# A change to a kernel

A Trainium2 kernel in Tile for eight cores. Each change is traced through the code before it is run; then its result is given, and at the end why.

## The inputs

From the reference program:

~~~python
kernel_name = 'mk_audio_tower_d1_tok_audfeat2048_r4_b63ad5'
~~~

The reference program's inputs, by name, type and shape, before any split over the cores:

~~~text
x: bfloat16 [128, 375, 64]
L0_tok_W: bfloat16 [1024, 512]
L0_tok_b: bfloat16 [512]
L0_tok_g1: bfloat16 [1024]
L0_tok_b1: bfloat16 [1024]
L0_tok_g2: bfloat16 [512]
L0_tok_b2: bfloat16 [512]
L0_attn_Wq: bfloat16 [512, 16, 128]
L0_attn_Wk: bfloat16 [512, 4, 128]
L0_attn_Wv: bfloat16 [512, 4, 128]
L0_attn_Wo: bfloat16 [2048, 512]
L0_ffn_gate_w: bfloat16 [512, 8]
L0_ffn_w1: bfloat16 [8, 512, 448]
L0_ffn_w2: bfloat16 [8, 448, 512]
L0_ffn_w3: bfloat16 [8, 512, 448]
L0_ffn_sw1: bfloat16 [512, 448]
L0_ffn_sw2: bfloat16 [448, 512]
L0_ffn_sw3: bfloat16 [512, 448]
L0_ffn_expert_bias: bfloat16 [8]
~~~

## The kernel

This version passes the check below.

~~~python
from contextlib import ExitStack
from concourse import mybir
import concourse.bass as bass
from concourse.masks import make_identity
from concourse.replica_groups import get_cc_xor_peer_info
F32 = mybir.dt.float32
F32R = mybir.dt.float32r
I32 = mybir.dt.int32
ET = mybir.EngineType
BF = mybir.dt.bfloat16
ACT = mybir.ActivationFunctionType
ALU = mybir.AluOpType
AX = mybir.AxisListType
NB = 16
NP = 23
NT = NB * NP
TS = [(0, 128), (128, 128), (256, 112)]
H, G, D = 16, 4, 128
E, HID = 8, 448
KB = 1024
EW = 3584 + 2048
def input_shard_spec():
    return {"x": (("core_a", "core_b", "hbm"), None, None)}
def kernel(tc, ins, outs):
    nc = tc.nc
    out = outs[0]
    x = ins["x"]
    with tc.sbuf_pool(name="wexp", bufs=1) as o1, tc.sbuf_pool(name="ovB", bufs=1) as ob, \
         tc.sbuf_pool(name="ovC", bufs=1) as oc, \
         tc.sbuf_pool(name="wts", bufs=1) as wp, tc.sbuf_pool(name="act", bufs=1) as ap, \
         tc.sbuf_pool(name="tmp", bufs=2) as tp:
        nc.scalar.preload_act_table_set("natural_log_exp_and_others")
        ident = wp.tile([128, 128], BF, name="ident")
        make_identity(nc, ident[:])
        xt = [o1.tile([128, 1024], BF, name=f"xt{i}", offset=2 * KB * i) for i in range(3)]
        wtok = o1.tile([128, 8, 512], BF, name="wtok", offset=6 * KB)
        wr = o1.tile([128, 8, 512], F32R, name="wr", offset=14 * KB)
        xT = o1.tile([128, 8, NT], F32R, name="xT", offset=30 * KB)
        def load_x(q, i, row, b0, nb, p0, np_):
            src = x[b0:b0 + nb, p0 * 16:(p0 + np_) * 16, :].rearrange("b (p i) f -> b p (i f)", i=16)
            dst = xt[i][row:row + nb * np_, :]
            if nb == 1:
                q.dma_start(out=dst, in_=src[0])
            else:
                q.dma_start(out=dst.rearrange("(b p) f -> b p f", p=np_), in_=src)
        vecs = wp.tile([16, 128], BF, name="vecs")
        brow = wp.tile([1, 512], BF, name="brow")
        pieces = []
        for b in range(NB):
            t0 = b * NP
            while t0 < (b + 1) * NP:
                i = t0 // 128
                t1 = min((b + 1) * NP, (i + 1) * 128)
                pieces.append((i, t0 - i * 128, b, 1, t0 - b * NP, t1 - t0))
                t0 = t1
        nc.sync.dma_start(out=vecs[0:8, :], in_=ins["L0_tok_g1"].rearrange("(k p) -> k p", p=128))
        nc.scalar.dma_start(out=vecs[8:16, :], in_=ins["L0_tok_b1"].rearrange("(k p) -> k p", p=128))
        wsrc = ins["L0_tok_W"].rearrange("(k p) h -> p k h", p=128)
        qs = [nc.sync, nc.scalar]
        for j in range(4):
            load_x(qs[j % 2], *pieces[j])
        for j in range(4, 12):
            load_x(nc.gpsimd, *pieces[j])
        for j in range(4):
            qs[j % 2].dma_start(out=wtok[:, 2 * j:2 * j + 2, :], in_=wsrc[:, 2 * j:2 * j + 2, :])
        for j in range(12, len(pieces)):
            load_x(qs[j % 2], *pieces[j])
        nc.scalar.dma_start(out=brow[:], in_=ins["L0_tok_b"].rearrange("(o h) -> o h", o=1))
        bc = o1.tile([128, 2, 512], BF, name="bc", offset=42 * KB)
        for j, nm in enumerate(["L0_tok_g2", "L0_tok_b2"]):
            nc.gpsimd.dma_start(out=bc[:, j, :], in_=ins[nm][:].partition_broadcast(128))
        ebias = wp.tile([128, 8], BF, name="ebias")
        nc.gpsimd.dma_start(out=ebias[:], in_=ins["L0_ffn_expert_bias"][:].partition_broadcast(128))
        wk = ob.tile([128, 4, 512], BF, name="wk", offset=0)
        nc.sync.dma_start(out=wk[:], in_=ins["L0_attn_Wk"].rearrange("(k p) h d -> p k (h d)", p=128))
        wv = ob.tile([128, 4, 512], BF, name="wv", offset=4 * KB)
        nc.sync.dma_start(out=wv[:], in_=ins["L0_attn_Wv"].rearrange("(k p) h d -> p k (h d)", p=128))
        wq = [oc.tile([128, 4, 512], BF, name=f"wq{g}", offset=4 * g * KB) for g in range(G)]
        qsrc = ins["L0_attn_Wq"].rearrange("(k p) h d -> p k (h d)", p=128)
        for g in range(G):
            nc.sync.dma_start(out=wq[g][:], in_=qsrc[:, :, g * 512:(g + 1) * 512])
        wo = [ob.tile([128, 4, 512], BF, name=f"wo{g}", offset=(8 + 4 * g) * KB) for g in range(G)]
        osrc = ins["L0_attn_Wo"].rearrange("(h p) c -> p h c", p=128)
        for g in range(G):
            nc.sync.dma_start(out=wo[g][:], in_=osrc[:, 4 * g:4 * g + 4, :])
        wg = wp.tile([128, 4, 8], BF, name="wg")
        nc.sync.dma_start(out=wg[:], in_=ins["L0_ffn_gate_w"].rearrange("(k p) e -> p k e", p=128))
        def load_ffn(t, s1, s3, s2):
            a = t[:, 0:3584].rearrange("p (k c) -> p k c", k=4)
            c = t[:, 3584:EW].rearrange("p (k c) -> p k c", k=4)
            s1 = s1.rearrange("(k p) h -> p k h", p=128)
            s3 = s3.rearrange("(k p) h -> p k h", p=128)
            nc.sync.dma_start(out=a[:, :, 0:384], in_=s1[:, :, 0:384])
            nc.sync.dma_start(out=a[:, :, 512:896], in_=s3[:, :, 0:384])
            nc.sync.dma_start(out=a[:, :, 384:448], in_=s3[:, :, 384:448])
            nc.sync.dma_start(out=a[:, :, 448:512], in_=s1[:, :, 384:448])
            nc.sync.dma_start(out=c[:, 0:3, :], in_=s2[0:384, :].rearrange("(k p) c -> p k c", p=128))
            nc.sync.dma_start(out=c[0:64, 3, :], in_=s2[384:448, :])
        wsh = wp.tile([128, EW], BF, name="wsh")
        load_ffn(wsh[:], ins["L0_ffn_sw1"], ins["L0_ffn_sw3"], ins["L0_ffn_sw2"])
        identF = wp.tile([128, 128], F32, name="identF")
        nc.vector.tensor_copy(identF[:], ident[:])
        ones = wp.tile([128, 128], BF, name="ones")
        nc.vector.memset(ones[:], 1.0)
        eps6 = wp.tile([128, 1], F32, name="eps6")
        nc.vector.memset(eps6[:], 1e-6)
        eps5 = wp.tile([128, 1], F32, name="eps5")
        nc.vector.memset(eps5[:], 1e-5)
        lnsc = wp.tile([128, 1], F32, name="lnsc")
        nc.vector.memset(lnsc[:], -0.5 * 4.852030263919617)
        iota8 = wp.tile([128, 3, 8], F32, name="iota8")
        nc.gpsimd.iota(iota8[:], pattern=[[0, 3], [1, 8]], base=0, channel_multiplier=0,
                       allow_small_or_imprecise_dtypes=True)
        wgr = wp.tile([128, 4, 8], F32R, name="wgr")
        tri = wp.tile([128, 128], BF, name="tri")
        nc.gpsimd.memset(tri[:], 1.0)
        nc.gpsimd.affine_select(tri[:], tri[:], pattern=[[1, 128]], compare_op=ALU.is_gt, fill=0.0, base=0,
                                channel_multiplier=-1)
        ones8 = wp.tile([128, 8], F32, name="ones8")
        nc.vector.memset(ones8[:], 1.0)
        slotid = wp.tile([128, 6], F32, name="slotid")
        nc.gpsimd.iota(slotid[:], pattern=[[128, 6]], base=0, channel_multiplier=1, allow_small_or_imprecise_dtypes=True)
        rsel = wp.tile([2, 2, 128], F32, name="rsel")
        nc.vector.tensor_copy(rsel[:], identF[0:2, 0:2].unsqueeze(2).to_broadcast([2, 2, 128]))
        def rstd_of(var, eps, P, nm):
            r = tp.tile([128, 1], F32, name="rs_" + nm, tag="rstd", bufs=6)
            nc.scalar.activation(r[:P], var, ACT.Ln, bias=eps[:P])
            nc.scalar.activation(r[:P], r[:P], ACT.Exp, scale=-0.5)
            return r
        def stats(src_chunks, P):
            nch = len(src_chunks)
            st = tp.tile([128, nch, 6], F32, name="st", tag=f"st{nch}", bufs=3)
            for j, s in enumerate(src_chunks):
                nc.vector.bn_stats(st[:P, j, :], s)
            mv = tp.tile([128, 2], F32, name="mv", tag="mv", bufs=6)
            nc.vector.bn_aggr(mv[:P], st[:P])
            return mv
        def neg_mean_rstd(mv, r, P):
            nb = tp.tile([128, 1], F32, name="nb", tag="nb", bufs=4)
            nc.vector.tensor_scalar(nb[:P], mv[:P, 0:1], r[:P], -1.0, ALU.mult, ALU.mult)
            return nb
        h1 = [ap.tile([128, 512], F32, name=f"h1_{i}") for i in range(3)]
        OC = 16 * KB
        xqT = oc.tile([128, 4, NT], BF, name="xqT", offset=OC)
        xqP = oc.tile([128, 4, NB, 32], BF, name="xqP", offset=OC + 3 * KB)
        kT = oc.tile([128, G, NT], BF, name="kT", offset=OC + 7 * KB)
        vt = oc.tile([128, 4, 512], BF, name="vt", offset=OC + 10 * KB)
        PB = 55 * KB
        oT = oc.tile([128, H, NT], BF, name="oT", offset=OC + 14 * KB)
        nc.gpsimd.memset(xqP[:], 0.0)
        gb = wp.tile([128, 16], F32, name="gb")
        gbr = wp.tile([128, 8, 2], F32R, name="gbr")
        pick1 = wp.tile([1, 2], BF, name="pick1")
        nc.vector.memset(pick1[:], 0.0)
        nc.vector.memset(pick1[:, 1:2], 1.0)
        cs = o1.tile([2, 512], F32R, name="cs", offset=47 * KB)
        with tc.psum_pool(name="ps1", bufs=1) as pp:
            mstack = ExitStack()
            mstack.enter_context(tc.manual_schedule(engines={ET.PE, ET.DVE, ET.Activation}))
            warm = o1.tile([128, 512], BF, name="warm", offset=60 * KB)
            nc.vector.memset(warm[:], 0.0)
            pwm = pp.tile([128, 512], F32, name="pwm", tag="mm", bufs=3)
            for j in range(10):
                nc.tensor.matmul(pwm[:], warm[:, 0:128], warm[:], start=True, stop=True)
            pv_ = pp.tile([128, 16], BF, name="pvec", tag="sm", bufs=2)
            nc.tensor.transpose(pv_[:], vecs[:], ident[0:16, 0:16])
            nc.vector.tensor_copy(gb[:], pv_[:])
            nc.vector.tensor_copy(gbr[:], pv_[:].rearrange("p (t k) -> p k t", t=2))
            mx_, ep_ = {}, {}
            def emit_xt(i):
                t0, P = TS[i]
                for q in range(2):
                    ptr = pp.tile([128, 4, 128], BF, name="ptr", tag="tr", bufs=2)
                    for k in range(4):
                        nc.tensor.transpose(ptr[:, k, :P], xt[i][:P, (4 * q + k) * 128:(4 * q + k + 1) * 128], ident[:P, :P])
                    for k in range(4):
                        kk = 4 * q + k
                        if k % 2:
                            nc.scalar.activation(xT[:, kk, t0:t0 + P], ptr[:, k, :P], ACT.Copy, scale=gb[:, kk:kk + 1])
                        else:
                            nc.vector.tensor_scalar_mul(xT[:, kk, t0:t0 + P], ptr[:, k, :P], gb[:, kk:kk + 1])
            def emit_stats(i):
                t0, P = TS[i]
                mv = stats([xt[i][:P, 0:512], xt[i][:P, 512:1024]], P)
                ms = tp.tile([128, 2], F32, name="ms", tag="ms", bufs=3)
                nc.vector.tensor_scalar_mul(ms[:P, 0:1], mv[:P, 0:1], -1.0)
                nc.scalar.activation(ms[:P, 1:2], mv[:P, 1:2], ACT.Ln, bias=eps6[:P])
                nc.scalar.activation(ms[:P, 1:2], ms[:P, 1:2], ACT.Exp, scale=0.5)
                epb = tp.tile([128, 1], F32, name="epb", tag="epb", bufs=3)
                nc.vector.tensor_scalar(epb[:P], mv[:P, 1:2], 1e-6, 1e-6, ALU.add, ALU.mult)
                ep_[i] = epb
                mx_[i] = ms
            def emit_al(i):
                t0, P = TS[i]
                pm = pp.tile([2, 128], F32, name="pm", tag="sm", bufs=2)
                nc.tensor.transpose(pm[:, :P], mx_[i][:P, :], identF[:P, :P])
                al = tp.tile([2, 128], F32R, name="al", tag="al", bufs=3)
                nc.vector.tensor_copy(al[:, :P], pm[:, :P])
                mx_[i] = al
            def conv(k):
                if k % 2:
                    nc.scalar.copy(wr[:, k, :], wtok[:, k, :])
                else:
                    nc.vector.tensor_copy(wr[:, k, :], wtok[:, k, :])
            pcs = pp.tile([2, 512], F32, name="pcs", tag="cs", bufs=1)
            pw = [pp.tile([128, 512], F32, name=f"ps{i}", tag="mm", bufs=3) for i in range(3)]
            def mm_tok(i, k):
                t0, P = TS[i]
                nc.tensor.matmul(pw[i][:P], xT[:, k, t0:t0 + P], wr[:, k, :], start=(k == 0), stop=False)
            def aug(i):
                t0, P = TS[i]
                nc.tensor.matmul(pw[i][:P], mx_[i][:, :P], cs[:], start=False, stop=True)
            emit_xt(0)
            for k in range(4):
                conv(k)
            emit_xt(1)
            for k in range(4, 8):
                conv(k)
            for k in range(8):
                nc.tensor.matmul(pcs[:], gbr[:, k, :], wr[:, k, :], start=(k == 0), stop=False)
                mm_tok(0, k)
            nc.tensor.matmul(pcs[:], pick1[:], brow[:], start=False, stop=True)
            emit_stats(0)
            emit_xt(2)
            nc.scalar.copy(cs[:], pcs[:])
            emit_al(0)
            for k in range(2):
                mm_tok(1, k)
            aug(0)
            emit_stats(1)
            emit_al(1)
            for k in range(2, 8):
                mm_tok(1, k)
            aug(1)
            emit_stats(2)
            emit_al(2)
            for k in range(8):
                mm_tok(2, k)
            aug(2)
            mvs, rr, xqs = {}, {}, {}
            def st_a(i):
                t0, P = TS[i]
                mv = stats([pw[i][:P]], P)
                r = tp.tile([128, 1], F32, name="rs_b", tag="rstd", bufs=6)
                nc.scalar.activation(r[:P], mv[:P, 1:2], ACT.Ln, bias=ep_[i][:P])
                nc.scalar.activation(r[:P], r[:P], ACT.Exp, scale=-0.5)
                mvs[i], rr[i] = mv, r
            def st_b(i):
                t0, P = TS[i]
                hh = o1.tile([128, 512], F32, name=f"hh{i}", offset=(51 + 2 * i) * KB)
                nc.vector.scalar_tensor_tensor(hh[:P], pw[i][:P], mvs[i][:P, 0:1], bc[:P, 0, :], ALU.subtract, ALU.mult)
                nc.vector.scalar_tensor_tensor(h1[i][:P], hh[:P], rr[i][:P], bc[:P, 1, :], ALU.mult, ALU.add)
                mv = stats([h1[i][:P]], P)
                rr[i] = rstd_of(mv[:P, 1:2], eps5, P, "c")
                mvs[i] = mv
            def st_n(i):
                t0, P = TS[i]
                xq = o1.tile([128, 512], BF, name=f"xq{i}", offset=(57 + i) * KB)
                nc.vector.tensor_scalar(xq[:P], h1[i][:P], mvs[i][:P, 0:1], rr[i][:P], ALU.subtract, ALU.mult)
                pt2 = pp.tile([128, 4, 128], BF, name="pt2", tag="tr", bufs=2)
                for k in range(4):
                    nc.tensor.transpose(pt2[:, k, :P], xq[:P, k * 128:(k + 1) * 128], ident[:P, :P])
                nc.scalar.copy(xqT[:, :, t0:t0 + P], pt2[:, :, :P])
            st_a(0)
            st_b(0)
            st_a(1)
            st_n(0)
            st_b(1)
            st_a(2)
            st_n(1)
            st_b(2)
            st_n(2)
            mstack.close()
        h2 = h1
        xfT = oc.tile([128, 4, NT], BF, name="xfT", offset=0)
        xfB = oc.tile([128, 3, 512], BF, name="xfB", offset=9 * KB)
        xfR = oc.tile([128, 4, NT], F32R, name="xfR", offset=3 * KB)
        with tc.psum_pool(name="ps2", bufs=1) as pp:
            def mm_bank():
                return pp.tile([128, 512], F32, name="mmb", tag="mm", bufs=4)
            nc.vector.tensor_copy(xqP[:, :, :, 0:NP], xqT[:].rearrange("p k (b t) -> p k b t", t=NP))
            ks, pks_ = [], []
            for g in range(G):
                pk = mm_bank()
                pks_.append(pk)
                for k in range(4):
                    nc.tensor.matmul(pk[:, :256], wk[:, k, g * 128:(g + 1) * 128], xqT[:, k, :256],
                                     start=(k == 0), stop=(k == 3))
            for g in range(G):
                pk = pks_[g]
                for k in range(4):
                    nc.tensor.matmul(pk[:, 256:NT], wk[:, k, g * 128:(g + 1) * 128], xqT[:, k, 256:NT],
                                     start=(k == 0), stop=(k == 3))
                kr = o1.tile([128, NT], BF, name=f"kr{g}", offset=60 * KB + g * 736)
                nc.vector.tensor_copy(kr[:], pk[:, :NT])
                ksq = o1.tile([128, NT], BF, name=f"ksq{g}", offset=63 * KB + g * 736)
                nc.scalar.activation(ksq[:], pk[:, :NT], ACT.Square)
                ks.append((kr, ksq))
            prob = [o1.tile([92, NB, 32], BF, name=f"prob{g}", offset=PB + g * KB) for g in range(G)]
            for g in range(G):
                nc.gpsimd.memset(prob[g][:], 0.0)
            wx = {}
            def load_expert(e):
                wx[e] = o1.tile([128, EW], BF, name=f"wx{e}", offset=11 * e * KB)
                nc.gpsimd.memset(wx[e][64:128, EW - 512:EW], 0.0)
                load_ffn(wx[e][:], ins["L0_ffn_w1"][e], ins["L0_ffn_w3"][e], ins["L0_ffn_w2"][e])
            for e in (6, 7, 0, 1, 2, 3, 4):
                load_expert(e)
            def emit_k2(g):
                kr, ksq = ks[g]
                pks = pp.tile([128, 512], F32, name="pks", tag="S", bufs=1)
                nc.tensor.matmul(pks[:, :NT], ones[:], ksq[:], start=True, stop=True)
                rk = tp.tile([128, NT], F32, name="rk", tag="rk", bufs=2)
                nc.scalar.activation(rk[:], pks[:, :NT], ACT.Ln, bias=eps6[:], scale=1.0 / 128)
                nc.scalar.activation(rk[:], rk[:], ACT.Exp, scale=-0.5)
                nc.vector.tensor_mul(kT[:, g, :], kr[:], rk[:])
            def emit_v(bb):
                pvv = mm_bank()
                for k in range(4):
                    nc.tensor.matmul(pvv[:], xqP[:, k, 4 * bb:4 * bb + 4, :], wv[:, k, :], start=(k == 0), stop=(k == 3))
                nc.scalar.copy(vt[:, bb, :], pvv[:])
            st_ = {}
            def emit_q(g):
                qT = tp.tile([128, NB, 4, NP], BF, name="qT", tag="qT")
                qsq = tp.tile([128, NB, 4, NP], BF, name="qsq", tag="qsq")
                for hh_ in range(4):
                    pq = mm_bank()
                    for k in range(4):
                        nc.tensor.matmul(pq[:, :NT], wq[g][:, k, hh_ * 128:(hh_ + 1) * 128], xqT[:, k, :NT],
                                         start=(k == 0), stop=(k == 3))
                    pqv = pq[:, :NT].rearrange("p (b t) -> p b t", t=NP)
                    if hh_ % 2 == 0:
                        nc.vector.tensor_copy(qT[:, :, hh_, :], pqv)
                    else:
                        nc.scalar.copy(qT[:, :, hh_, :], pqv)
                nc.vector.tensor_mul(qsq[:], qT[:], qT[:])
                st_["q", g] = (qT, qsq)
            def emit_s(g):
                qT, qsq = st_["q", g]
                pS = pp.tile([92, 512], F32, name="pS", tag="S", bufs=1)
                S = pS[:, 0:NT].rearrange("p (b t) -> p b t", t=NP)
                pr = pS[:, NT:NT + NB]
                for b in range(NB):
                    nc.tensor.matmul(S[:, b, :], qT[:, b], kT[:, g, b * NP:(b + 1) * NP],
                                     start=True, stop=True)
                for b in range(NB):
                    nc.tensor.matmul(pr[:, b:b + 1], qsq[:, b], ones[:, 0:1], start=True, stop=True)
                rq = tp.tile([92, NB], F32, name="rq", tag="rq")
                nc.scalar.activation(rq[:], pr, ACT.Ln, bias=eps6[:92], scale=1.0 / 128)
                nc.scalar.activation(rq[:], rq[:], ACT.Exp, bias=lnsc[:92], scale=-0.5)
                mx = tp.tile([92, NB], F32, name="mx", tag="mx")
                nc.vector.reduce_max(mx[:], S, axis=AX.X)
                sc = tp.tile([92, NB, NP], F32, name="sc", tag="sc")
                nc.vector.tensor_sub(sc[:], S, mx[:].unsqueeze(2).to_broadcast([92, NB, NP]))
                nc.vector.tensor_mul(sc[:], sc[:], rq[:].unsqueeze(2).to_broadcast([92, NB, NP]))
                nc.scalar.activation(sc[:], sc[:], ACT.Exp)
                st_["s", g] = sc
            def emit_p(g):
                sc = st_["s", g]
                sm = tp.tile([92, NB], F32, name="sm", tag="sm")
                nc.vector.reduce_sum(sm[:], sc[:], axis=AX.X)
                nc.vector.reciprocal(sm[:], sm[:])
                nc.vector.tensor_mul(prob[g][:, :, 0:NP], sc[:], sm[:].unsqueeze(2).to_broadcast([92, NB, NP]))
            def emit_t(g):
                pT = pp.tile([128, 4, 92], BF, name="pT", tag="mm", bufs=4)
                for bb in range(4):
                    nc.tensor.transpose(pT[:, bb, :], prob[g][:, 4 * bb:4 * bb + 4, :], ident[:92, :92])
                PT = tp.tile([128, 4, 92], BF, name="PT", tag="PT")
                nc.vector.tensor_copy(PT[:], pT[:])
                st_["t", g] = PT
            def emit_pv(g):
                PT = st_["t", g]
                for j in range(4):
                    po = mm_bank()
                    for bb in range(4):
                        nc.tensor.matmul(po[:, bb * 92:(bb + 1) * 92],
                                         vt[32 * j:32 * j + NP, bb, g * 128:(g + 1) * 128],
                                         PT[32 * j:32 * j + NP, bb, :], start=True, stop=True)
                    dst = oT[:, 4 * g:4 * g + 4, :].rearrange("p h (bb j t) -> p j bb h t", j=4, t=NP)[:, j]
                    src = po[:, :NT].rearrange("p (bb h t) -> p bb h t", h=4, t=NP)
                    if j % 2:
                        nc.scalar.copy(dst, src)
                    else:
                        nc.vector.tensor_copy(dst, src)
            nc.gpsimd.memset(xfB[96:128, 2, :], 0.0)
            pso = [pp.tile([128, 512], F32, name=f"pso{i}", tag=f"wo{i}", bufs=1) for i in range(3)]
            def emit_res(i):
                t0, P = TS[i]
                nc.tensor.matmul(pso[i][:P], identF[:P, :P], h1[i][:P], start=True, stop=False)
            def emit_wo(g, i):
                t0, P = TS[i]
                for h in range(4 * g, 4 * g + 4):
                    nc.tensor.matmul(pso[i][:P], oT[:, h, t0:t0 + P], wo[g][:, h % 4, :], start=False, stop=(h == H - 1))
            emit_k2(0)
            emit_q(0)
            emit_k2(1)
            emit_v(0)
            emit_v(1)
            emit_k2(2)
            emit_v(2)
            emit_v(3)
            emit_k2(3)
            emit_s(0)
            emit_q(1)
            emit_p(0)
            emit_s(1)
            emit_t(0)
            emit_q(2)
            emit_pv(0)
            emit_p(1)
            emit_s(2)
            emit_t(1)
            emit_q(3)
            emit_pv(1)
            emit_p(2)
            emit_s(3)
            for i in range(3):
                emit_res(i)
            emit_t(2)
            emit_wo(0, 0)
            emit_wo(1, 0)
            emit_pv(2)
            emit_p(3)
            emit_wo(0, 1)
            emit_wo(1, 1)
            emit_wo(2, 0)
            emit_t(3)
            emit_wo(2, 1)
            emit_pv(3)
            emit_wo(0, 2)
            mstack = ExitStack()
            mstack.enter_context(tc.manual_schedule(engines={ET.PE, ET.DVE, ET.Activation}))
            emit_wo(3, 0)
            emit_wo(3, 1)
            mvs, rr, xfs = {}, {}, {}
            def ln_a(i):
                t0, P = TS[i]
                mvs[i] = stats([pso[i][:P]], P)
                rr[i] = rstd_of(mvs[i][:P, 1:2], eps5, P, "d")
            def ln_b(i):
                t0, P = TS[i]
                xf = tp.tile([128, 512], F32, name="xf", tag="hh", bufs=2)
                nc.vector.tensor_scalar(xf[:P], pso[i][:P], mvs[i][:P, 0:1], rr[i][:P], ALU.subtract, ALU.mult)
                nc.gpsimd.tensor_copy(xfB[:P, i, :], xf[:P])
                xfs[i] = xf
            def ln_t(i):
                t0, P = TS[i]
                xf = xfs[i]
                pt2 = mm_bank()
                p4 = pt2[:].rearrange("p (k t) -> p k t", k=4)
                for k in range(4):
                    nc.tensor.transpose(p4[:, k, :P], xf[:P, k * 128:(k + 1) * 128], identF[:P, :P])
                nc.scalar.copy(xfR[:, :, t0:t0 + P], p4[:, :, :P])
                nc.vector.tensor_copy(xfT[:, :, t0:t0 + P], p4[:, :, :P])
            ln_a(0)
            emit_wo(1, 2)
            ln_a(1)
            ln_b(0)
            emit_wo(2, 2)
            emit_wo(3, 2)
            ln_t(0)
            ln_b(1)
            ln_a(2)
            ln_t(1)
            ln_b(2)
            ln_t(2)
            for i, (t0, P) in enumerate(TS):
                nc.scalar.copy(h2[i][:P], pso[i][:P])
            mstack.close()
        load_expert(5)
        nc.vector.tensor_copy(wgr[:], wg[:])
        lg = ap.tile([128, 3, 8], F32, name="lg")
        nc.vector.memset(lg[:], 0.0)
        mine = oc.tile([128, 3, 512], BF, name="mine", offset=12 * KB)
        nc.gpsimd.memset(mine[96:128, 2, :], 0.0)
        every = ob.tile([128, 8, 3, 512], BF, name="every", offset=0)
        s12b = oc.tile([128, 2, NT], F32, name="s12b", offset=3 * KB)
        iota1 = oc.tile([128, NT], F32, name="iota1", offset=6 * KB)
        hS = oc.tile([128, 4, NT], BF, name="hS", offset=OC)
        slF = [oc.tile([128, 4, NT], BF, name=f"slF{i}", offset=OC + (3 + 3 * i) * KB) for i in range(2)]
        bbF = [oc.tile([128, 4, NT], BF, name=f"bbF{i}", offset=OC + (9 + 3 * i) * KB) for i in range(2)]
        yTc = oc.tile([128, 4, 2 * NT + NT], BF, name="yTc", offset=OC + 15 * KB)
        with tc.psum_pool(name="ps4", bufs=1) as pp:
            def mm_bank():
                return pp.tile([128, 512], F32, name="mmc", tag="mm", bufs=5)
            for t in slF + bbF:
                nc.gpsimd.memset(t[:], 0.0)
            nc.gpsimd.iota(iota1[:], pattern=[[1, NT]], base=1, channel_multiplier=0, allow_small_or_imprecise_dtypes=True)
            ytb = [pp.tile([128, 512], F32, name=f"ytb{i}") for i in range(2)]
            for t in ytb:
                nc.vector.memset(t[:, 256:NT], 0.0)
            def shared_mm(c0, c1):
                n = c1 - c0
                a = wsh[:, 0:3584].rearrange("p (k c) -> p k c", k=4)
                banks = []
                for j, col in enumerate((0, 512, 128, 640, 256, 768, 384)):
                    pw = ytb[j - 5] if j >= 5 else mm_bank()
                    for k in range(4):
                        nc.tensor.matmul(pw[:, :n], a[:, k, col:col + 128], xfT[:, k, c0:c1], start=(k == 0), stop=(k == 3))
                    banks.append(pw)
                return banks
            def shared_act(banks, c0, c1):
                n = c1 - c0
                for m in range(4):
                    sl = slF[m % 2]
                    pa = banks[2 * m]
                    if m < 3:
                        pg = banks[2 * m + 1]
                        nc.scalar.activation(sl[:, m, c0:c1], pa[:, :n], ACT.Silu)
                        nc.vector.tensor_mul(hS[:, m, c0:c1], sl[:, m, c0:c1], pg[:, :n])
                    else:
                        nc.scalar.activation(sl[0:64, m, c0:c1], pa[64:128, :n], ACT.Silu)
                        nc.vector.tensor_mul(hS[0:64, m, c0:c1], sl[0:64, m, c0:c1], pa[0:64, :n])
            def shared_out(i):
                t0, P = TS[i]
                c = wsh[:, 3584:EW].rearrange("p (k c) -> p k c", k=4)
                py = mm_bank()
                for k in range(4):
                    hi = 64 if k == 3 else 128
                    nc.tensor.matmul(py[:P], hS[0:hi, k, t0:t0 + P], c[0:hi, k, :], start=(k == 0), stop=(k == 3))
                nc.vector.tensor_add(h2[i][:P], py[:P], h2[i][:P])
            pl = pp.tile([128, 3, 8], F32, name="pl", tag="pl")
            for i, (t0, P) in enumerate(TS):
                for k in range(4):
                    nc.tensor.matmul(pl[:P, i, :], xfR[:, k, t0:t0 + P], wgr[:, k, :], start=(k == 0), stop=(k == 3))
                nc.vector.tensor_copy(lg[:P, i, :], pl[:P, i, :])
                if i == 1:
                    bk1 = shared_mm(0, 256)
            def sm_tile(nm, w=8):
                return tp.tile([128, 3, w], F32, name=nm, tag=nm, bufs=1)
            def b8(t):
                return t[:].to_broadcast([128, 3, 8])
            nm = sm_tile("nm", 1)
            nc.vector.tensor_reduce(nm[:], lg[:], axis=AX.X, op=ALU.max)
            se = sm_tile("se")
            nc.vector.tensor_sub(se[:], lg[:], b8(nm))
            nc.scalar.activation(se[:], se[:], ACT.Exp)
            shared_act(bk1, 0, 256)
            bk2 = shared_mm(256, NT)
            ssum = sm_tile("ssum", 1)
            nc.vector.reduce_sum(ssum[:], se[:], axis=AX.X)
            nc.vector.reciprocal(ssum[:], ssum[:])
            nc.vector.tensor_mul(se[:], se[:], b8(ssum))
            sb_ = sm_tile("sb_")
            nc.vector.tensor_add(sb_[:], se[:], ebias[:].unsqueeze(1).to_broadcast([128, 3, 8]))
            picks = []
            for rnd in range(2):
                m = sm_tile(f"m{rnd}", 1)
                nc.vector.tensor_reduce(m[:], sb_[:], axis=AX.X, op=ALU.max)
                eq = sm_tile(f"eq{rnd}")
                nc.vector.tensor_tensor(eq[:], sb_[:], b8(m), ALU.is_lt)
                nc.vector.scalar_tensor_tensor(eq[:], eq[:], 16.0, iota8[:], ALU.mult, ALU.add)
                ix = sm_tile(f"ix{rnd}", 1)
                nc.vector.tensor_reduce(ix[:], eq[:], axis=AX.X, op=ALU.min)
                oh = sm_tile(f"oh{rnd}")
                nc.vector.tensor_tensor(oh[:], iota8[:], b8(ix), ALU.is_equal)
                picks.append(oh)
                if rnd == 0:
                    nc.vector.scalar_tensor_tensor(sb_[:], oh[:], -1e30, sb_[:], ALU.mult, ALU.add)
            msk = tp.tile([128, 3, 8], BF, name="msk", tag="msk", bufs=1)
            nc.vector.tensor_add(msk[:], picks[0][:], picks[1][:])
            shared_act(bk2, 256, NT)
            pos = pp.tile([128, 4, 8], F32, name="pos", tag="pl")
            for i, (t0, P) in enumerate(TS):
                nc.tensor.matmul(pos[:, 3, :], ones[:P, :], msk[:P, i, :], start=(i == 0), stop=(i == 2))
            for i, (t0, P) in enumerate(TS):
                for j in range(i + 1):
                    Pj = TS[j][1]
                    lt = tri if i == j else ones
                    nc.tensor.matmul(pos[:P, i, :], lt[:Pj, :P], msk[:Pj, j, :], start=(j == 0), stop=(j == i))
            cnt = tp.tile([128, 8], F32, name="cnt", tag="cnt", bufs=1)
            nc.vector.tensor_copy(cnt[:], pos[:, 3, :])
            ci = tp.tile([128, 16], I32, name="ci", tag="ci", bufs=1)
            nc.vector.tensor_scalar(ci[:, 0:8], cnt[:], 1.0, None, ALU.max)
            tpos = sm_tile("tpos")
            nc.vector.memset(tpos[:], 0.0)
            for i, (t0, P) in enumerate(TS):
                nc.vector.scalar_tensor_tensor(tpos[:P, i, :], pos[:P, i, :], 1.0, msk[:P, i, :], ALU.add, ALU.mult)
            base = tp.tile([128, 8], F32, name="base", tag="base", bufs=1)
            nc.vector.tensor_tensor_scan(base[:], ones8[:], cnt[:], 0.0, ALU.mult, ALU.add)
            nc.vector.tensor_sub(base[:], base[:], cnt[:])
            nc.vector.tensor_copy(ci[:, 8:16], base[:])
            ok = "counts of one core's 368 tokens"
            _, nv = nc.values_load_multi_w_load_instructions(
                ci[0:1, 0:8], engines=(ET.PE, ET.Activation, ET.DVE), min_val=1, max_val=NT,
                skip_runtime_bounds_check_because=ok)
            _, bv = nc.values_load_multi_w_load_instructions(
                ci[0:1, 8:16], engines=(ET.Activation, ET.DVE), min_val=0, max_val=2 * NT,
                skip_runtime_bounds_check_because=ok)
            have = set()
            def dyn(eng, a, e):
                if (eng.engine, e) not in have:
                    have.add((eng.engine, e))
                    eng.move_shape([eng.shape_register(e)], [[(1, nv[e])]])
                return a.shape_from_register(eng.shape_register(e))
            Ps, xss, hts = {}, {}, {}
            for i in range(3):
                shared_out(i)
            def emit_P(e):
                Pe = tp.tile([128, 3, NT], BF, name="Pe", tag="hh", bufs=2)
                eng = nc.vector
                for i, (t0, P) in enumerate(TS):
                    o_, i_ = Pe[:, i, :], iota1[:]
                    if e > 0:
                        o_, i_ = dyn(eng, o_, e), dyn(eng, i_, e)
                    eng.tensor_scalar(o_, i_, tpos[:, i, e:e + 1], se[:, i, e:e + 1], ALU.is_equal, ALU.mult)
                Ps[e] = Pe
            def emit_gather(e):
                Pe = Ps[e]
                xs = tp.tile([128, 4, NT], BF, name="xs", tag="qT")
                for c in range(4):
                    pgx = mm_bank()
                    for i, (t0, P) in enumerate(TS):
                        nc.tensor.matmul(dyn(nc.tensor, pgx[:, :NT], e), xfB[:, i, c * 128:(c + 1) * 128],
                                         dyn(nc.tensor, Pe[:, i, :], e), start=(i == 0), stop=(i == 2))
                    nc.scalar.activation(dyn(nc.scalar, xs[:, c, :], e), dyn(nc.scalar, pgx[:, :NT], e), ACT.Copy)
                xss[e] = xs
            def emit_in(e, m):
                xs = xss[e]
                a = wx[e][:, 0:3584].rearrange("p (k c) -> p k c", k=4)
                sl, bb = slF[e % 2], bbF[e % 2]
                pa = mm_bank()
                cols = [(pa, m * 128)]
                if m < 3:
                    pg = mm_bank()
                    cols.append((pg, 512 + m * 128))
                for pw, c0 in cols:
                    for k in range(4):
                        nc.tensor.matmul(dyn(nc.tensor, pw[:, :NT], e), a[:, k, c0:c0 + 128],
                                         dyn(nc.tensor, xs[:, k, :], e), start=(k == 0), stop=(k == 3))
                if m < 3:
                    nc.scalar.activation(dyn(nc.scalar, sl[:, m, :], e), dyn(nc.scalar, pa[:, :NT], e), ACT.Silu)
                    nc.vector.tensor_copy(dyn(nc.vector, bb[:, m, :], e), dyn(nc.vector, pg[:, :NT], e))
                else:
                    nc.scalar.activation(dyn(nc.scalar, sl[0:64, m, :], e), dyn(nc.scalar, pa[64:128, :NT], e), ACT.Silu)
                    nc.vector.tensor_copy(dyn(nc.vector, bb[0:64, m, :], e), dyn(nc.vector, pa[0:64, :NT], e))
                if m == 0:
                    hts[e] = tp.tile([128, 4, NT], BF, name="ht", tag="qsq")
                if m % 2:
                    nc.vector.tensor_mul(hts[e][:, m - 1:m + 1, :], sl[:, m - 1:m + 1, :], bb[:, m - 1:m + 1, :])
            def emit_out(e, c):
                ht = hts[e]
                c2 = wx[e][:, 3584:EW].rearrange("p (k c) -> p k c", k=4)
                yb = ytb[c % 2]
                for k in range(4):
                    nc.tensor.matmul(dyn(nc.tensor, yb[:, :NT], e), c2[:, k, c * 128:(c + 1) * 128],
                                     dyn(nc.tensor, ht[:, k, :], e), start=(k == 0), stop=(k == 3))
                if c == 3:
                    nc.vector.tensor_copy(yTc[:, c, bass.ds(bv[e], NT)], yb[:, :NT])
                else:
                    nc.scalar.copy(yTc[:, c, bass.ds(bv[e], NT)], yb[:, :NT])
            emit_P(0)
            emit_P(1)
            emit_gather(0)
            emit_gather(1)
            sa = sm_tile("sa")
            nc.vector.memset(sa[:], 0.0)
            for i, (t0, P) in enumerate(TS):
                nc.vector.tensor_add(sa[:P, i, :], pos[:P, i, :], base[:P])
            s12 = tp.tile([128, 2, 3], F32, name="s12", tag="s12", bufs=1)
            for r in range(2):
                nc.vector.tensor_mul(picks[r][:], picks[r][:], sa[:])
                nc.vector.reduce_sum(s12[:, r, :], picks[r][:], axis=AX.X)
            psT = pp.tile([2, NT], F32, name="psT", tag="pl")
            for i, (t0, P) in enumerate(TS):
                nc.tensor.transpose(psT[:, t0:t0 + P], s12[:P, :, i], identF[:P, :P])
            s12T = tp.tile([2, NT], F32, name="s12T", tag="sc")
            nc.vector.tensor_copy(s12T[:], psT[:])
            for r in range(2):
                pb = mm_bank()
                nc.tensor.matmul(pb[:, :NT], rsel[:, r, :], s12T[:], start=True, stop=True)
                nc.vector.tensor_copy(s12b[:, r, :], pb[:, :NT])
            PT = []
            for s_ in range(6):
                t1 = tp.tile([128, NT], BF, name="t1", tag="PTa", bufs=2)
                nc.gpsimd.tensor_scalar(t1[:], s12b[:, 0, :], slotid[:, s_:s_ + 1], None, ALU.is_equal)
                t2 = tp.tile([128, NT], BF, name="t2", tag="PTb", bufs=6)
                nc.gpsimd.tensor_scalar(t2[:], s12b[:, 1, :], slotid[:, s_:s_ + 1], None, ALU.is_equal)
                nc.gpsimd.tensor_add(t2[:], t2[:], t1[:])
                PT.append(t2)
            for e in range(E):
                if e + 2 < E:
                    emit_P(e + 2)
                for m in range(4):
                    emit_in(e, m)
                    if e >= 1 and m >= 1:
                        emit_out(e - 1, m - 1)
                if e + 2 < E:
                    emit_gather(e + 2)
                if e >= 1:
                    emit_out(e - 1, 3)
            for c in range(4):
                emit_out(E - 1, c)
            ysl = oc.tile([128, 6, 512], BF, name="ysl", offset=0)
            SW = [128] * 5 + [2 * NT - 640]
            for s_ in range(6):
                w = SW[s_]
                pt = pp.tile([128, 512], BF, name="pty", tag="mm", bufs=5)
                for c in range(4):
                    nc.tensor.transpose(pt[:w, c * 128:(c + 1) * 128], yTc[:, c, s_ * 128:s_ * 128 + w], ident[:])
                if s_ % 2:
                    nc.scalar.copy(ysl[:w, s_, :], pt[:w])
                else:
                    nc.vector.tensor_copy(ysl[:w, s_, :], pt[:w])
            for i, (t0, P) in enumerate(TS):
                py = mm_bank()
                for s_ in range(6):
                    w = SW[s_]
                    nc.tensor.matmul(py[:P], PT[s_][:w, t0:t0 + P], ysl[:w, s_, :], start=(s_ == 0), stop=(s_ == 5))
                nc.vector.tensor_add(mine[:P, i, :], py[:P], h2[i][:P])
        of = out.rearrange("(r b) p c -> r (b p) c", r=8)
        with tc.collective(replica_groups=[list(range(8))], shared_outs=[every[:]], sems=3) as cc:
            for arm in tc.SwitchCoreId([ET.Pool, ET.SP]):
                rank = arm.logical % 8
                if rank != 0:
                    info = get_cc_xor_peer_info(arm.logical, rank, node_id_4=arm.node_id_4)
                    for i, (t0, P) in enumerate(TS):
                        cc.remote_dma(every[:, rank, i, :], mine[:, i, :], remote_sem=cc.sems[i],
                                      pid=info.peer_pid, routing_id=info.peer_routing_id,
                                      dma_engine_mask=info.peer_dma_mask)
                else:
                    cc.wait_entry_barrier(synchronizes=[every[:]])
                    need = sum(bin(get_cc_xor_peer_info(arm.logical + r, r, node_id_4=arm.node_id_4).peer_dma_mask).count("1")
                               for r in range(1, 8))
                    for i, (t0, P) in enumerate(TS):
                        nc.sync.dma_start(out=of[0, t0:t0 + P, :], in_=mine[:P, i, :])
                        cc.wait_inc(cc.sems[i], need, acquire=[every[:, :, i, :]])
                        nc.sync.dma_start(out=of[1:8, t0:t0 + P, :].rearrange("r p c -> p r c"), in_=every[:P, 1:8, i, :])
~~~

## The check

Each version is built for the chip and then run in the instruction-level simulator with its race detector on. The run must end, and the outputs must be finite and agree with the reference within bounds. A version can fail by a data race, a semaphore race, a deadlock, NaN or inf, wrong values, a read of memory that it has not written, or a refusal by the build. The simulator fills memory that was never written with NaN and refuses most reads of bytes that still belong to an earlier tile. Tile gives a tile its slot at its first write; tiles of one tag take their slots in the order in which the code first writes them, while other ready work may be reordered; a deadlock over slots is found when the kernel is built.

## Change 1, to the kernel above

~~~diff
--- before.py
+++ after.py
@@ -45,27 +45,20 @@
                 q.dma_start(out=dst.rearrange("(b p) f -> b p f", p=np_), in_=src)
         vecs = wp.tile([16, 128], BF, name="vecs")
         brow = wp.tile([1, 512], BF, name="brow")
-        pieces = []
-        for b in range(NB):
-            t0 = b * NP
-            while t0 < (b + 1) * NP:
-                i = t0 // 128
-                t1 = min((b + 1) * NP, (i + 1) * 128)
-                pieces.append((i, t0 - i * 128, b, 1, t0 - b * NP, t1 - t0))
-                t0 = t1
         nc.sync.dma_start(out=vecs[0:8, :], in_=ins["L0_tok_g1"].rearrange("(k p) -> k p", p=128))
         nc.scalar.dma_start(out=vecs[8:16, :], in_=ins["L0_tok_b1"].rearrange("(k p) -> k p", p=128))
         wsrc = ins["L0_tok_W"].rearrange("(k p) h -> p k h", p=128)
-        qs = [nc.sync, nc.scalar]
-        for j in range(4):
-            load_x(qs[j % 2], *pieces[j])
-        for j in range(4, 12):
-            load_x(nc.gpsimd, *pieces[j])
-        for j in range(4):
-            qs[j % 2].dma_start(out=wtok[:, 2 * j:2 * j + 2, :], in_=wsrc[:, 2 * j:2 * j + 2, :])
-        for j in range(12, len(pieces)):
-            load_x(qs[j % 2], *pieces[j])
-        nc.scalar.dma_start(out=brow[:], in_=ins["L0_tok_b"].rearrange("(o h) -> o h", o=1))
+        load_x(nc.sync, 0, 0, 0, 5, 0, NP)
+        load_x(nc.scalar, 0, 115, 5, 1, 0, 13)
+        nc.sync.dma_start(out=wtok[:, 0:2, :], in_=wsrc[:, 0:2, :])
+        load_x(nc.scalar, 1, 0, 5, 1, 13, 10)
+        load_x(nc.sync, 1, 10, 6, 5, 0, NP)
+        load_x(nc.scalar, 1, 125, 11, 1, 0, 3)
+        for j in range(1, 4):
+            nc.sync.dma_start(out=wtok[:, 2 * j:2 * j + 2, :], in_=wsrc[:, 2 * j:2 * j + 2, :])
+        load_x(nc.sync, 2, 0, 11, 1, 3, 20)
+        load_x(nc.sync, 2, 20, 12, 4, 0, NP)
+        nc.gpsimd.dma_start(out=brow[:], in_=ins["L0_tok_b"].rearrange("(o h) -> o h", o=1))
         bc = o1.tile([128, 2, 512], BF, name="bc", offset=42 * KB)
         for j, nm in enumerate(["L0_tok_g2", "L0_tok_b2"]):
             nc.gpsimd.dma_start(out=bc[:, j, :], in_=ins[nm][:].partition_broadcast(128))
@@ -99,7 +92,6 @@
         wsh = wp.tile([128, EW], BF, name="wsh")
         load_ffn(wsh[:], ins["L0_ffn_sw1"], ins["L0_ffn_sw3"], ins["L0_ffn_sw2"])
         identF = wp.tile([128, 128], F32, name="identF")
-        nc.vector.tensor_copy(identF[:], ident[:])
         ones = wp.tile([128, 128], BF, name="ones")
         nc.vector.memset(ones[:], 1.0)
         eps6 = wp.tile([128, 1], F32, name="eps6")
@@ -121,7 +113,7 @@
         slotid = wp.tile([128, 6], F32, name="slotid")
         nc.gpsimd.iota(slotid[:], pattern=[[128, 6]], base=0, channel_multiplier=1, allow_small_or_imprecise_dtypes=True)
         rsel = wp.tile([2, 2, 128], F32, name="rsel")
-        nc.vector.tensor_copy(rsel[:], identF[0:2, 0:2].unsqueeze(2).to_broadcast([2, 2, 128]))
+        nc.gpsimd.tensor_copy(rsel[:], identF[0:2, 0:2].unsqueeze(2).to_broadcast([2, 2, 128]))
         def rstd_of(var, eps, P, nm):
             r = tp.tile([128, 1], F32, name="rs_" + nm, tag="rstd", bufs=6)
             nc.scalar.activation(r[:P], var, ACT.Ln, bias=eps[:P])
@@ -147,9 +139,8 @@
         vt = oc.tile([128, 4, 512], BF, name="vt", offset=OC + 10 * KB)
         PB = 55 * KB
         oT = oc.tile([128, H, NT], BF, name="oT", offset=OC + 14 * KB)
-        nc.gpsimd.memset(xqP[:], 0.0)
         gb = wp.tile([128, 16], F32, name="gb")
-        gbr = wp.tile([128, 8, 2], F32R, name="gbr")
+        gbr = wp.tile([128, 8, 2], BF, name="gbr")
         pick1 = wp.tile([1, 2], BF, name="pick1")
         nc.vector.memset(pick1[:], 0.0)
         nc.vector.memset(pick1[:, 1:2], 1.0)
@@ -157,12 +148,13 @@
         with tc.psum_pool(name="ps1", bufs=1) as pp:
             mstack = ExitStack()
             mstack.enter_context(tc.manual_schedule(engines={ET.PE, ET.DVE, ET.Activation}))
+            nc.vector.tensor_copy(identF[:], ident[:])
             warm = o1.tile([128, 512], BF, name="warm", offset=60 * KB)
             nc.vector.memset(warm[:], 0.0)
             pwm = pp.tile([128, 512], F32, name="pwm", tag="mm", bufs=3)
             for j in range(10):
                 nc.tensor.matmul(pwm[:], warm[:, 0:128], warm[:], start=True, stop=True)
-            pv_ = pp.tile([128, 16], BF, name="pvec", tag="sm", bufs=2)
+            pv_ = pp.tile([128, 16], BF, name="pvec", tag="sm", bufs=1)
             nc.tensor.transpose(pv_[:], vecs[:], ident[0:16, 0:16])
             nc.vector.tensor_copy(gb[:], pv_[:])
             nc.vector.tensor_copy(gbr[:], pv_[:].rearrange("p (t k) -> p k t", t=2))
@@ -170,15 +162,13 @@
             def emit_xt(i):
                 t0, P = TS[i]
                 for q in range(2):
-                    ptr = pp.tile([128, 4, 128], BF, name="ptr", tag="tr", bufs=2)
+                    ptr = pp.tile([128, 4, 128], BF, name="ptr", tag="tr", bufs=3)
                     for k in range(4):
                         nc.tensor.transpose(ptr[:, k, :P], xt[i][:P, (4 * q + k) * 128:(4 * q + k + 1) * 128], ident[:P, :P])
-                    for k in range(4):
-                        kk = 4 * q + k
-                        if k % 2:
-                            nc.scalar.activation(xT[:, kk, t0:t0 + P], ptr[:, k, :P], ACT.Copy, scale=gb[:, kk:kk + 1])
-                        else:
-                            nc.vector.tensor_scalar_mul(xT[:, kk, t0:t0 + P], ptr[:, k, :P], gb[:, kk:kk + 1])
+                    if q:
+                        nc.scalar.copy(xT[:, 4:8, t0:t0 + P], ptr[:, :, :P])
+                    else:
+                        nc.vector.tensor_copy(xT[:, 0:4, t0:t0 + P], ptr[:, :, :P])
             def emit_stats(i):
                 t0, P = TS[i]
                 mv = stats([xt[i][:P, 0:512], xt[i][:P, 512:1024]], P)
@@ -192,16 +182,18 @@
                 mx_[i] = ms
             def emit_al(i):
                 t0, P = TS[i]
-                pm = pp.tile([2, 128], F32, name="pm", tag="sm", bufs=2)
+                pm = pp.tile([2, 128], F32, name="pm", tag="sm", bufs=1)
                 nc.tensor.transpose(pm[:, :P], mx_[i][:P, :], identF[:P, :P])
                 al = tp.tile([2, 128], F32R, name="al", tag="al", bufs=3)
                 nc.vector.tensor_copy(al[:, :P], pm[:, :P])
                 mx_[i] = al
             def conv(k):
-                if k % 2:
-                    nc.scalar.copy(wr[:, k, :], wtok[:, k, :])
+                if k in (1, 4, 7):
+                    nc.scalar.activation(wr[:, k, :], wtok[:, k, :], ACT.Copy, scale=gb[:, k:k + 1])
+                elif k in (2, 5):
+                    nc.gpsimd.tensor_scalar(wr[:, k, :], wtok[:, k, :], gb[:, k:k + 1], None, ALU.mult)
                 else:
-                    nc.vector.tensor_copy(wr[:, k, :], wtok[:, k, :])
+                    nc.vector.tensor_scalar_mul(wr[:, k, :], wtok[:, k, :], gb[:, k:k + 1])
             pcs = pp.tile([2, 512], F32, name="pcs", tag="cs", bufs=1)
             pw = [pp.tile([128, 512], F32, name=f"ps{i}", tag="mm", bufs=3) for i in range(3)]
             def mm_tok(i, k):
@@ -211,31 +203,33 @@
                 t0, P = TS[i]
                 nc.tensor.matmul(pw[i][:P], mx_[i][:, :P], cs[:], start=False, stop=True)
             emit_xt(0)
-            for k in range(4):
-                conv(k)
+            emit_stats(0)
+            conv(0)
+            conv(1)
             emit_xt(1)
+            conv(2)
+            conv(3)
+            emit_al(0)
             for k in range(4, 8):
                 conv(k)
+            emit_xt(2)
             for k in range(8):
-                nc.tensor.matmul(pcs[:], gbr[:, k, :], wr[:, k, :], start=(k == 0), stop=False)
+                nc.tensor.matmul(pcs[:], gbr[:, k, :], wtok[:, k, :], start=(k == 0), stop=False)
                 mm_tok(0, k)
             nc.tensor.matmul(pcs[:], pick1[:], brow[:], start=False, stop=True)
-            emit_stats(0)
-            emit_xt(2)
             nc.scalar.copy(cs[:], pcs[:])
-            emit_al(0)
-            for k in range(2):
-                mm_tok(1, k)
+            emit_stats(1)
+            mm_tok(1, 0)
+            mm_tok(1, 1)
             aug(0)
-            emit_stats(1)
-            emit_al(1)
             for k in range(2, 8):
                 mm_tok(1, k)
+            emit_al(1)
             aug(1)
             emit_stats(2)
-            emit_al(2)
             for k in range(8):
                 mm_tok(2, k)
+            emit_al(2)
             aug(2)
             mvs, rr, xqs = {}, {}, {}
             def st_a(i):
@@ -247,9 +241,16 @@
                 mvs[i], rr[i] = mv, r
             def st_b(i):
                 t0, P = TS[i]
+                nb = neg_mean_rstd(mvs[i], rr[i], P)
                 hh = o1.tile([128, 512], F32, name=f"hh{i}", offset=(51 + 2 * i) * KB)
-                nc.vector.scalar_tensor_tensor(hh[:P], pw[i][:P], mvs[i][:P, 0:1], bc[:P, 0, :], ALU.subtract, ALU.mult)
-                nc.vector.scalar_tensor_tensor(h1[i][:P], hh[:P], rr[i][:P], bc[:P, 1, :], ALU.mult, ALU.add)
+                nc.scalar.activation(hh[:P], pw[i][:P], ACT.Identity, bias=nb[:P], scale=rr[i][:P])
+                if i == 1:
+                    nc.vector.tensor_mul(hh[:P], hh[:P], bc[:P, 0, :])
+                else:
+                    nc.gpsimd.tensor_mul(hh[:P], hh[:P], bc[:P, 0, :])
+                nc.gpsimd.tensor_add(h1[i][:P], hh[:P], bc[:P, 1, :])
+            def st_c(i):
+                t0, P = TS[i]
                 mv = stats([h1[i][:P]], P)
                 rr[i] = rstd_of(mv[:P, 1:2], eps5, P, "c")
                 mvs[i] = mv
@@ -257,18 +258,21 @@
                 t0, P = TS[i]
                 xq = o1.tile([128, 512], BF, name=f"xq{i}", offset=(57 + i) * KB)
                 nc.vector.tensor_scalar(xq[:P], h1[i][:P], mvs[i][:P, 0:1], rr[i][:P], ALU.subtract, ALU.mult)
-                pt2 = pp.tile([128, 4, 128], BF, name="pt2", tag="tr", bufs=2)
+                pt2 = pp.tile([128, 4, 128], BF, name="pt2", tag="tr", bufs=3)
                 for k in range(4):
                     nc.tensor.transpose(pt2[:, k, :P], xq[:P, k * 128:(k + 1) * 128], ident[:P, :P])
                 nc.scalar.copy(xqT[:, :, t0:t0 + P], pt2[:, :, :P])
             st_a(0)
             st_b(0)
             st_a(1)
+            st_b(1)
+            st_c(0)
             st_n(0)
-            st_b(1)
             st_a(2)
+            st_b(2)
+            st_c(1)
             st_n(1)
-            st_b(2)
+            st_c(2)
             st_n(2)
             mstack.close()
         h2 = h1
@@ -278,6 +282,7 @@
         with tc.psum_pool(name="ps2", bufs=1) as pp:
             def mm_bank():
                 return pp.tile([128, 512], F32, name="mmb", tag="mm", bufs=4)
+            nc.gpsimd.memset(xqP[:, :, :, NP:32], 0.0)
             nc.vector.tensor_copy(xqP[:, :, :, 0:NP], xqT[:].rearrange("p k (b t) -> p k b t", t=NP))
             ks, pks_ = [], []
             for g in range(G):
@@ -430,6 +435,7 @@
             emit_wo(0, 2)
             mstack = ExitStack()
             mstack.enter_context(tc.manual_schedule(engines={ET.PE, ET.DVE, ET.Activation}))
+            nc.vector.tensor_copy(wgr[:], wg[:])
             emit_wo(3, 0)
             emit_wo(3, 1)
             mvs, rr, xfs = {}, {}, {}
@@ -468,7 +474,6 @@
                 nc.scalar.copy(h2[i][:P], pso[i][:P])
             mstack.close()
         load_expert(5)
-        nc.vector.tensor_copy(wgr[:], wg[:])
         lg = ap.tile([128, 3, 8], F32, name="lg")
         nc.vector.memset(lg[:], 0.0)
         mine = oc.tile([128, 3, 512], BF, name="mine", offset=12 * KB)
~~~

### Trace

1. Hunks in order.
   - Loads: the `pieces` loop is replaced by eight `load_x` calls. `wtok` moves mostly to the sync queue, and `brow` to gpsimd.
   - `identF`: its early `nc.vector.tensor_copy(identF[:], ident[:])` is removed.
   - `rsel`: the copy moves from vector to gpsimd, at the same place in the code.
   - `xqP`: the whole-tile memset goes. `gbr` becomes BF.
   - `ps1`: the `identF` copy appears as the first instruction of the manual section. Tag `sm` goes from 2 to 1, and `tr` from 2 to 3.
   - `emit_xt`: plain copies with no gain. `conv` takes the gain, with k = 2, 5 on gpsimd.
   - Order of stats, transposes and matmuls changes; `pcs` now multiplies `gbr` by `wtok`.
   - `st_b` uses ACT Identity and gpsimd, and `st_c` is split off.
   - `ps2`: memset of `xqP` columns 23 to 31. The `wgr` copy moves earlier.

2. Loads. Does every row of `xt` get its token? Batches 0 to 4 give 5·23 = 115 rows of `xt0`. Batch 5, positions 0 to 12, fills rows 115 to 127. In `xt1`, batch 5 positions 13 to 22 fill rows 0 to 9, batches 6 to 10 fill rows 10 to 124, and batch 11 positions 0 to 2 fill rows 125 to 127. In `xt2`, batch 11 positions 3 to 22 fill rows 0 to 19, and batches 12 to 15 fill rows 20 to 111. That is 128, 128 and 112, which agrees with `TS`. The `wtok` pairs are 0 and then 1 to 3, so all eight k are loaded.

3. `identF`. Who writes it before its first read? In code order the tile is declared by `identF = wp.tile([128, 128], F32, name="identF")`, and nothing now follows that writes it. The next line to name it is `nc.gpsimd.tensor_copy(rsel[:], identF[0:2, 0:2].unsqueeze(2).to_broadcast([2, 2, 128]))`. The only writer, `nc.vector.tensor_copy(identF[:], ident[:])`, now stands after `with tc.psum_pool(name="ps1", bufs=1) as pp:` and the opening of `manual_schedule`. Many lines separate the two, and the writer is later.

4. Could the scheduler still put the writer first? Dependencies are tracked from the accesses as the code issues them. The `rsel` copy comes first, so it has no earlier write of `identF` to wait for. The later vector copy overwrites bytes that were read before, so the edge, if any, makes the write wait for the read. No recorded edge sends the data from the write to this read. Moving the read to gpsimd also removes program order on one engine as an excuse, but even on vector the read would be first. `identF` gets its slot at its first write, so at the read it has never been given contents.

5. What does the read meet? Partitions 0 and 1, two floats each, have not been written under this name. That is a read of unwritten memory, which the check treats as a failure; were it allowed, NaN would enter `rsel`, then `nc.tensor.matmul(pb[:, :NT], rsel[:, r, :], s12T[:], start=True, stop=True)` and the slot comparison. This fault is on every schedule. The printed lines do not show whether the builder reports it earlier by its own bookkeeping.

6. PSUM in `ps1`. Tags: `mm` 3, `sm` 1, `tr` 3, `cs` 1, together 8 banks of 8. `sm` passes from `pvec` to three `pm` tiles in turn. `pvec` is read by the `gb` and `gbr` copies before `pm` of tile 0 is written, and each `pm` is read by its `al` copy before the next. The third `mm` tile of `pw` takes the bank of `pwm`, whose ten matmuls come first on PE. The count fits.

7. Arithmetic of the gain. `wr` is now g·W and `xT` is raw x, so `mm_tok` gives the same product as before. `pcs` row 0 is the sum of g·W and row 1 the sum of b·W, since `gbr` column t is g, then b; `pick1` adds `brow` to row 1. Both operands of each `pcs` matmul are now BF. The operands of `mm_tok` remain F32R. No factor is counted twice.

8. Manual order. `emit_al(0)` needs `ms` of tile 0, produced by `emit_stats(0)` earlier on DVE and ACT. `aug(0)` needs `cs`, copied on ACT after the last `pcs` matmul, which PE issues before `aug(0)`. `aug(1)` follows `emit_al(1)`, and `aug(2)` follows `emit_al(2)`. The gpsimd `conv(2)` and `conv(5)` need `gb` from DVE, which is written ahead of them. No cycle appears.

9. `st_b`. Is the gpsimd work legal? Its operands `hh`, `bc` and `h1` are all SBUF; the Trainium skill's PSUM page bars GpSimd from PSUM, and here the PSUM read of `pw[i]` is on ACT. `hh` = (x − mean)·r through `nb` = −mean·r, then gain and bias, which is the old formula. `st_c(i)` reads `h1[i]` after the add, and Tile orders that cross-engine edge.

10. `xqP`. Columns 23 to 31 are set by the memset and 0 to 22 by the copy, both before `emit_v` reads it, so the tile is covered. `wgr` is copied from `wg`, loaded long before, and its reader in `ps4` comes later.

11. Weighing. Loads, banks, algebra and `xqP` hold. The `rsel` copy reads `identF` ahead of its only write on every schedule, and no printed line supplies those bytes. The forecast is a failure by reading memory not yet written; a refusal at build or a NaN would be other faces of the same fault, ranked after it.

Verdict before the run: it reads memory that it has not written, or goes out of bounds (chance of passing: 4 in 100).

### Result

The version read memory that it had not written, or went out of bounds.

~~~text
concourse.bass_interp.WorkerFailure: Worker process crashed during simulation: 1 (exit code 1), 2 (exit code 1), 3 (exit code 1), 4 (exit code 1), 5 (exit code 1), 6 (exit code 1), 7 (exit code 1), 8 (exit code 1)
Worker 1 raised RuntimeError: Attempt to read data for sbuf tensor identF_174 (id: 29) accessed memory that's uninitialized
(The other workers' errors are in this exception's `raised`, and on stderr.)
~~~

## Trying a fix

Step 3 already found this fault. The message's `identF_174` is the tile `identF`; all eight workers failed, and worker 1's text says its bytes are uninitialized, which fits the `rsel` copy standing ahead of the only `identF` write. A repair must issue that copy after the write; placing it directly behind keeps both moves.

~~~diff
--- before.py
+++ after.py
@@ -114,5 +114,4 @@
         nc.gpsimd.iota(slotid[:], pattern=[[128, 6]], base=0, channel_multiplier=1, allow_small_or_imprecise_dtypes=True)
         rsel = wp.tile([2, 2, 128], F32, name="rsel")
-        nc.gpsimd.tensor_copy(rsel[:], identF[0:2, 0:2].unsqueeze(2).to_broadcast([2, 2, 128]))
         def rstd_of(var, eps, P, nm):
             r = tp.tile([128, 1], F32, name="rs_" + nm, tag="rstd", bufs=6)
@@ -150,4 +149,5 @@
             mstack.enter_context(tc.manual_schedule(engines={ET.PE, ET.DVE, ET.Activation}))
             nc.vector.tensor_copy(identF[:], ident[:])
+            nc.gpsimd.tensor_copy(rsel[:], identF[0:2, 0:2].unsqueeze(2).to_broadcast([2, 2, 128]))
             warm = o1.tile([128, 512], BF, name="warm", offset=60 * KB)
             nc.vector.memset(warm[:], 0.0)
~~~

The gpsimd copy now follows the write of `identF` in code order, so Tile records the dependency and makes it wait. Every other reader of `identF` stands later still. `rsel` is first used in `ps4`, and gpsimd is outside the manual engine set, so no cycle arises. No tile or bank is added. The remaining risk is a second fault in the reordered section, such as a slot wait or a numeric bound, but the traced banks and algebra hold. Chance of passing: 88 in 100.

The patched version read memory that it had not written, or went out of bounds.

~~~text
concourse.bass_interp.WorkerFailure: Worker process crashed during simulation: 1 (exit code 1), 2 (exit code 1), 3 (exit code 1), 4 (exit code 1), 5 (exit code 1), 6 (exit code 1), 7 (exit code 1), 8 (exit code 1)
Worker 1 raised ValueError: xt0_118: access pattern [[23552, 5], [1, 23552]] at element offset 0, with 2-byte elements, spans bytes [0, 47104) of each partition, counted from the tensor's first byte there, but the tensor's bytes there are [0, 2048). On trn2 a run past the end does not wrap into the next partition: it lands on whatever is allocated after the tensor in the same one. Keep the access inside the tensor, or allocate one tensor that covers the whole range
(The other workers' errors are in this exception's `raised`, and on stderr.)
~~~

### A second try, on top of the first

The first fault is gone, and one that it hid now shows; step 2 checked only row counts. `load_x(nc.sync, 0, 0, 0, 5, 0, NP)` takes the `nb > 1` branch, whose rearrange makes dim 0 the batch. A row of `xt0` is 1024 elements, so that dim steps 23·1024 = 23552, five times. The 23 rows and their elements form a run of 23552, or 47104 bytes at 2 each, against 2048 in the partition. The Trainium skill's DMA page takes partitions from dim 0 only. The old `pieces` always had `nb` 1. The calls for batches 6 to 10 and 12 to 15 slip likewise. One DMA per batch inside `load_x` mends all three calls and keeps their queues.

~~~diff
--- before.py
+++ after.py
@@ -39,9 +39,6 @@
         def load_x(q, i, row, b0, nb, p0, np_):
             src = x[b0:b0 + nb, p0 * 16:(p0 + np_) * 16, :].rearrange("b (p i) f -> b p (i f)", i=16)
-            dst = xt[i][row:row + nb * np_, :]
-            if nb == 1:
-                q.dma_start(out=dst, in_=src[0])
-            else:
-                q.dma_start(out=dst.rearrange("(b p) f -> b p f", p=np_), in_=src)
+            for b in range(nb):
+                q.dma_start(out=xt[i][row + b * np_:row + (b + 1) * np_, :], in_=src[b])
         vecs = wp.tile([16, 128], BF, name="vecs")
         brow = wp.tile([1, 512], BF, name="brow")
~~~

Each DMA now writes at most 23 whole rows with the partition in dim 0, the form that the passing kernel used. Rows per tile stay 128, 128 and 112, so coverage holds. Three calls become fourteen DMAs, which adds no space and no bank. The remaining risk is a further fault in the reordered manual section that neither run reached, since this failure struck at the first loads; no cycle was found there. Chance of passing: 87 in 100.

The patched version passed the check.

The pass confirms both patches together; the patched version was not run on a chip. It cures both faults: the `rsel` copy reads written bytes, and each load keeps its partitions in dim 0. It gives up loading several batches by one DMA, but keeps the queues. No other printed place needs the same repair. "that neither run reached" is not shown: the messages do not say how far the manual section had run.

## Why change 1 failed

Two rules decide the case. Tile draws dependencies in the order in which the code issues the accesses, so no edge carries a later write back to an earlier read. Before the change, `nc.vector.tensor_copy(identF[:], ident[:])` stood just under the tile's declaration, and the `rsel` copy was ordered behind it.

The second rule is about the loads. An SBUF access takes its partitions from dim 0 alone, and a later dim only moves along the partition. The branch of `load_x` for more than one batch broke this before the change, but `pieces` never called it. The three calls with 5, 5 and 4 batches were the first to enter it.

A chip could give wrong values by either fault, though this was not run. `rsel` would take whatever bytes lay in the space of `identF`, and a matmul spreads it into the slot comparison. In the three loads of several batches, all but the first row of each batch would land on whatever lies behind that row in the same partition, and leave rows of `xt` without their tokens.

The trace in hindsight. Step 3 decided the first fault. The second was missed: step 2 asked which rows receive their tokens and not how the destination pattern lays out its dims. Its row ranges for batches 0 to 4, 6 to 10 and 12 to 15 are those that the calls intend, but the calls do not fill them, so these statements are false of that version, and "Loads, banks, algebra and `xqP` hold" in step 11 is wrong about the loads. Two slips in step 1 do not affect the cause. "eight `load_x` calls" is wrong: the added lines hold seven, two for `xt0`, three for `xt1` and two for `xt2`. "`wtok` moves mostly to the sync queue" is also wrong: all four `wtok` loads are on sync. The first result settles step 5's doubt over how the fault shows: the build let the kernel through and the simulator refused the read. The patched version keeps the gpsimd `rsel` copy, the late `identF` write and the rest of the change after the loads, which supports steps 6 to 10.

To carry over. When a change moves the write that initialises a constant tile to a later place in Tile code, list every read of that tile and check that none is issued between the old place and the new one. When it calls a helper with arguments that open a branch never taken before, check that branch too: for a DMA, that the SBUF side steps partitions in dim 0 alone.
